# A change to a kernel

A Trainium2 kernel in Tile for eight cores. Each change is traced through the code before it is run; then its result is given, and at the end why.

## The inputs

From the reference program:

~~~python
kernel_name = 'mk_macaron_d1_jaxref_r4_f99b67'
~~~

The reference program's inputs, by name, type and shape, before any split over the cores:

~~~text
L0_attn_x: bfloat16 [4, 1024, 512]
L0_attn_Wq: bfloat16 [512, 512]
L0_attn_bq: bfloat16 [512]
L0_attn_Wk: bfloat16 [128, 512]
L0_attn_bk: bfloat16 [128]
L0_attn_Wv: bfloat16 [128, 512]
L0_attn_bv: bfloat16 [128]
L0_attn_Wo: bfloat16 [512, 512]
L0_attn_bo: bfloat16 [512]
L0_ffn_w_gate_up: bfloat16 [4096, 512]
L0_ffn_w_proj: bfloat16 [512, 2048]
~~~

## The kernel

This version passes the check below.

~~~python
import numpy as np
import ml_dtypes
import concourse.bass as bass
from concourse import mybir
from concourse.masks import make_identity
from concourse.kernels.custom_comms.mesh import (
    tile_mesh_allgather_device,
    tile_mesh_alltoall_device,
)
BF = mybir.dt.bfloat16
F32 = mybir.dt.float32
I32 = mybir.dt.int32
ACT = mybir.ActivationFunctionType
OP = mybir.AluOpType
AX = mybir.AxisListType
G8 = [list(range(8))]
CORES = ("core_a", "core_b", "hbm")
NB = 4
LN_EPS = 1e-5
RMS_EPS = 1.1920928955078125e-07
SQRT_MAGIC = float(0x1FBD1DF5)
EXP_SCALE = 0.25
SUM_MIN, SUM_MAX = 1e-32, 1e36
SHIFT = -26.0
M_BUFS = 3
def input_shard_spec():
    return {
        "L0_attn_x": (None, CORES, None),
        "L0_ffn_w_gate_up": (CORES, None),
        "L0_ffn_w_proj": (None, CORES),
    }
def _tables():
    pos = np.arange(1024, dtype=np.float64)[:, None]
    inv = 1.0 / 10000.0 ** (np.arange(0, 16, 2, dtype=np.float64) / 16)
    ang = pos * inv[None, :]
    c, s = np.cos(ang), np.sin(ang)
    rope = np.concatenate([c, c, -s, s], axis=1).astype(np.float32)
    k = np.arange(128)
    mask = (
        (k[:, None] // 32 == k[None, :] // 32)
        & (k[None, :] % 32 == 0)
        & (k[:, None] % 32 >= 1)
        & (k[:, None] % 32 <= 16)
    ).astype(ml_dtypes.bfloat16)
    return rope, mask
class Model:
    def __init__(self):
        self.pe = self.pool = 0.0
        self.busy = {"act": [], "dve": []}
        self.ready, self.used, self.slots = {}, {}, {}
        self.held = set()
    def hold(self, tile):
        self.held.add(tile[:].tensor.name)
    def drop(self, tile):
        self.held.discard(tile[:].tensor.name)
    def until(self, n):
        return 1e9 if n in self.held else self.used[n]
    def name(self, ap):
        return getattr(getattr(ap, "tensor", None), "name", None)
    def alloc(self, key, bufs, tile):
        n = tile[:].tensor.name
        slots = self.slots.setdefault(key, [])
        if len(slots) < bufs:
            slots.append(n)
            self.used[n] = 0.0
        else:
            old = min(slots, key=self.until)
            slots[slots.index(old)] = n
            self.used[n] = self.used[old]
        self.ready[n] = 0.0
    def free_at(self, key, bufs):
        slots = self.slots.get(key, [])
        return 0.0 if len(slots) < bufs else min(self.until(o) for o in slots)
    def at(self, out, ins):
        t = 0.0
        for a in ins:
            t = max(t, self.ready.get(self.name(a), 0.0))
        return max(t, self.used.get(self.name(out), 0.0) if self.ready.get(self.name(out)) == 0.0 else 0.0)
    def put(self, eng, dur, out, ins):
        t = self.at(out, ins)
        if eng in ("pe", "pool"):
            t = max(t, getattr(self, eng))
            setattr(self, eng, t + dur)
        else:
            iv = self.busy[eng]
            while len(iv) > 60:
                iv.pop(0)
            if iv:
                t = max(t, iv[0][0])
            for a, b in iv:
                if t + dur <= a:
                    break
                t = max(t, b)
            iv.append((t, t + dur))
            iv.sort()
        self.done(t + dur, out, ins)
    def done(self, end, out, ins):
        for a in ins:
            n = self.name(a)
            if n in self.used:
                self.used[n] = max(self.used[n], end + 0.1)
        n = self.name(out)
        if n:
            self.ready[n] = max(self.ready.get(n, 0.0), end + 0.15)
            self.used[n] = max(self.used.get(n, 0.0), end + 0.1)
class Eng:
    def __init__(self, model, eng, real):
        self.model, self.eng, self.real = model, eng, real
    def cost(self, meth, out, ins):
        n = 1
        for d in out.shape[1:]:
            n *= d
        m = 1
        for a in ins:
            k = 1
            for d in a.shape[1:]:
                k *= d
            m = max(m, k)
        if self.eng == "pe":
            return 0.014 + n * 0.00049 if meth == "matmul" else 0.066
        if self.eng == "act":
            return 0.05 + n * 0.00084
        if self.eng == "pool":
            if n == 1:
                return 0.505
            return 0.08 + n * (0.0021 if meth == "tensor_tensor" else 0.0011)
        n = max(n, m)
        bf = all(a.dtype == BF for a in [out, *ins])
        sb = all(a.space != bass.MemoryType.PSUM for a in [out, *ins])
        per = 0.00104
        if bf and meth == "tensor_tensor" and sb:
            per /= 2
        elif bf and meth in ("tensor_copy", "tensor_scalar"):
            per /= 4 if sb else 2
        return 0.09 + n * per
    def __getattr__(self, meth):
        fn = getattr(self.real, meth)
        def call(*args, **kw):
            r = fn(*args, **kw)
            aps = [a for a in [*args, *kw.values()] if hasattr(a, "tensor") and hasattr(a, "shape")]
            out, ins = aps[0], [a for a in aps[1:]]
            self.model.put(self.eng, self.cost(meth, out, ins), out, ins)
            return r
        return call
class Pool:
    def __init__(self, model, real, name, bufs):
        self.model, self.real, self.name, self.bufs = model, real, name, bufs
    def tile(self, shape, dtype, name, tag=None, bufs=None):
        kw = {}
        if tag:
            kw["tag"] = tag
        if bufs:
            kw["bufs"] = bufs
        t = self.real.tile(shape, dtype, name=name, **kw)
        self.model.alloc((self.name, tag or name), bufs or self.bufs, t)
        return t
class NC:
    pass
class Kern:
    def __init__(self, tc, ins, outs):
        self.tc, self.ins, self.out = tc, ins, outs[0]
        self.model = m = Model()
        self.raw = tc.nc
        self.nc = nc = NC()
        nc.inline_tensor, nc.sync = tc.nc.inline_tensor, tc.nc.sync
        nc.tensor = Eng(m, "pe", tc.nc.tensor)
        nc.scalar = Eng(m, "act", tc.nc.scalar)
        nc.vector = Eng(m, "dve", tc.nc.vector)
        nc.gpsimd = Eng(m, "pool", tc.nc.gpsimd)
    def bank_key(self):
        m = self.model
        c = [(m.free_at(("pm", "M"), M_BUFS), "M")]
        if not (self.attending or self.prepared):
            c += [(m.free_at(("pp", t), 1), t) for t in ("S0", "S1")]
            c += [(m.free_at(("pa", "AV"), 1), "AV")]
        return min(c)
    def bank(self, shape, dtype, name):
        tag = self.bank_key()[1]
        pool = {"M": self.pm, "AV": self.pa}.get(tag, self.pp)
        return pool.tile(shape, dtype, name=name, tag=tag)
    def arrives(self, src, dst, dur, barrier=0.8):
        m = self.model
        t = m.at(dst[:], [src[:]])
        t = max(t, m.pool + barrier)
        m.pool = t + 0.1
        m.done(t + 0.1, src[:], [src[:]])
        m.ready[m.name(dst[:])] = t + dur + 1.9
    def setup(self):
        nc, tc, ins, sp = self.nc, self.tc, self.ins, self.sp
        rope_np, mask_np = _tables()
        rope_d = nc.inline_tensor(rope_np, name="rope_tab")
        mask_d = nc.inline_tensor(mask_np, name="mask_tab")
        self.x0 = sp.tile([128, 512], BF, name="x0")
        self.x = sp.tile([128, NB - 1, 512], BF, name="x")
        self.idt = sp.tile([128, 128], BF, name="idt")
        make_identity(self.raw, self.idt[:])
        xin = ins["L0_attn_x"].rearrange("b p d -> p b d")
        gu = ins["L0_ffn_w_gate_up"].rearrange("(c p) d -> p c d", p=128)
        self.wnat = []
        for c in range(4):
            w = self.wk.tile([128, 512], BF, name="wnat", tag="wn", bufs=4)
            nc.sync.dma_start(out=w[:], in_=gu[:, c])
            self.wnat.append(w)
        self.pnat = self.wk.tile([128, 4, 256], BF, name="pnat", tag="p", bufs=5)
        self.raw.gpsimd.dma_start(out=self.x0[:], in_=ins["L0_attn_x"][0])
        self.raw.gpsimd.dma_start(
            out=self.pnat[:], in_=ins["L0_ffn_w_proj"].rearrange("(t p) h -> p t h", p=128)
        )
        nc.sync.dma_start(out=self.x[:], in_=xin[:, 1:4, :])
        self.mask = sp.tile([128, 128], BF, name="mask")
        self.rope = sp.tile([128, 32], F32, name="rope")
        self.bqkv = sp.tile([128, 768], BF, name="bqkv")
        self.bo = sp.tile([128, 512], BF, name="bo")
        self.anat = sp.tile([128, 10, 512], BF, name="anat", tag="big", bufs=2)
        nc.sync.dma_start(
            out=self.anat[:, 0:4, :], in_=ins["L0_attn_Wq"].rearrange("(t p) d -> p t d", p=128)
        )
        nc.sync.dma_start(out=self.anat[:, 4, :], in_=ins["L0_attn_Wk"][:, :])
        nc.sync.dma_start(out=self.anat[:, 5, :], in_=ins["L0_attn_Wv"][:, :])
        nc.sync.dma_start(out=self.bqkv[:, 0:512], in_=ins["L0_attn_bq"][:].partition_broadcast(128))
        nc.sync.dma_start(out=self.bqkv[:, 512:640], in_=ins["L0_attn_bk"][:].partition_broadcast(128))
        nc.sync.dma_start(out=self.bqkv[:, 640:768], in_=ins["L0_attn_bv"][:].partition_broadcast(128))
        nc.sync.dma_start(out=self.bo[:], in_=ins["L0_attn_bo"][:].partition_broadcast(128))
        pid = nc.sync.partition_id()
        nc.sync.dma_start(out=self.rope[:], in_=rope_d[bass.ds(pid * 128, 128), :])
        nc.sync.dma_start(out=self.mask[:], in_=mask_d[:, :])
        nc.sync.dma_start(
            out=self.anat[:, 6:10, :], in_=ins["L0_attn_Wo"].rearrange("(t p) d -> p t d", p=128)
        )
        self.ones = sp.tile([128, 1], BF, name="ones")
        nc.vector.memset(self.ones[:], 1.0)
        self.mhalf = sp.tile([128, 1], F32, name="mhalf")
        nc.vector.memset(self.mhalf[:], -0.5)
        self.send = []
    def send_buffer(self):
        nc = self.nc
        t = self.sp.tile([128, 8, 288], BF, name=f"send{len(self.send)}")
        nc.gpsimd.memset(t[:], 0.0)
        nc.gpsimd.memset(
            t[:, :, 128:256].rearrange("p r (i d) -> p r i d", d=32)[:, :, :, 0:1], 1.0
        )
        nc.gpsimd.memset(t[:, :, 256:257], 1.0)
        nc.gpsimd.memset(
            t[:, :, 0:128].rearrange("p r (i d) -> p r i d", d=32)[:, :, :, 0:1], SHIFT
        )
        self.send.append(t)
    def quant(self, n):
        nc, wk = self.nc, self.wk
        if n < 4:
            w, gs, pat = self.wnat[n][:], (8, 64), "p (g e) -> p g e"
            kw, kg = dict(e=64), None
        else:
            w, gs, pat = self.pnat[:, :, (n - 4) * 128 : (n - 3) * 128], (4, 2, 64), "p (t g e) -> p t g e"
            kw, kg = dict(e=64, g=2), dict(g=2)
        def big(t):
            return t.rearrange(pat, **kw)
        def small(t):
            return t[:].rearrange("p (t g) -> p t g", **kg) if kg else t[:]
        def bc(t):
            v = small(t)
            return v.unsqueeze(len(v.shape)).to_broadcast([128, *gs])
        wv = w.rearrange("p (g e) -> p g e", e=64) if n < 4 else w.rearrange("p t (g e) -> p t g e", e=64)
        pair = wk.tile([128, 2, 512], BF, name="q_aw", tag="p", bufs=5)
        aw, sg = pair[:, 0], pair[:, 1]
        nc.scalar.activation(big(aw), wv, ACT.Abs)
        nc.scalar.activation(big(sg), wv, ACT.Sign)
        ab = wk.tile([128, 8], F32, name="q_ab")
        nc.vector.tensor_reduce(small(ab), big(aw), AX.X, OP.add)
        s = wk.tile([128, 8], BF, name="q_s")
        nc.vector.tensor_scalar(s[:], ab[:], 1.0 / 64, 1e-8, OP.mult, OP.max)
        hs = wk.tile([128, 8], BF, name="q_hs")
        nc.vector.tensor_scalar(hs[:], s[:], 0.5, None, OP.mult)
        two = wk.tile([128, 2, 512], BF, name="q_two", tag="x2n", bufs=3)
        ss, mk = two[:, 0], two[:, 1]
        nc.gpsimd.tensor_tensor(big(ss), big(sg), bc(s), OP.mult)
        nc.vector.tensor_tensor(big(mk), big(aw), bc(hs), OP.is_gt)
        return mk, ss
    def g_weights(self):
        tc, nc = self.tc, self.nc
        q = {n: self.quant(n) for n in range(2)}
        self.wg = [self.sp.tile([128, 8, 512], BF, name=f"wg{c}") for c in range(4)]
        self.wp = [self.sp.tile([128, 8, 512], BF, name=f"wp{c}") for c in range(2)]
        dst = self.wg + self.wp
        with tc.collective(
            replica_groups=G8, shared_outs=[d[:] for d in dst], sems=6, stream="w"
        ) as cc:
            for n in range(6):
                qq = self.wk.tile([128, 512], BF, name="q_q", bufs=3)
                nc.vector.tensor_tensor(qq[:], q[n][0], q[n][1], OP.mult)
                if n + 2 < 6:
                    q[n + 2] = self.quant(n + 2)
                yield Y([qq], m=True)
                ps = self.bank([128, 4, 128], BF, name="tp")
                for k in range(4):
                    nc.tensor.transpose(ps[:, k, :], qq[:, k * 128 : (k + 1) * 128], self.idt[:])
                snd = self.wk.tile([128, 512], BF, name="w_snd", bufs=3)
                nc.scalar.copy(snd[:], ps[:].rearrange("p a b -> p (a b)"))
                cc.remote_dma_broadcast_einops(
                    dst[n][:], snd[:], remote_sem=cc.sems[n], repeat="R p f -> S p R f"
                )
                cc.wait_inc(cc.sems[n], 16, acquire=[dst[n][:]])
                self.arrives(snd, dst[n], 2.9, 0.0)
                arr = self.model.ready
                k0, k1 = dst[n][:].tensor.name, dst[n - 1][:].tensor.name
                if n:
                    arr[k0] = max(arr[k0], arr[k1] + 2.95)
        self.weights_done = True
        self.send_buffer()
    def g_attn_weights(self, lo, hi, at):
        nc, sp = self.nc, self.sp
        yield Y([], at=at)
        for t in range(lo, hi):
            ps = self.bank([128, 4, 128], BF, name="tp")
            for k in range(4):
                nc.tensor.transpose(
                    ps[:, k, :], self.anat[:, t, k * 128 : (k + 1) * 128], self.idt[:]
                )
            dst = (
                self.wqkv[:, :, t * 128 : (t + 1) * 128]
                if t < 6
                else self.wo[:, :, (t - 6) * 128 : (t - 5) * 128]
            )
            nc.scalar.copy(dst, ps[:])
            self.aw += 1
            yield Y([], m=True)
    def rsqrt(self, v, name):
        r = self.st.tile([128, 1], F32, name=name)
        self.nc.gpsimd.tensor_tensor(r[:], v, self.mhalf[:], OP.pow)
        return r[:]
    def ln(self, src):
        nc = self.nc
        st = self.st.tile([128, 6], F32, name="ln_st")
        nc.vector.bn_stats(st[:], src)
        mv = self.st.tile([128, 2], F32, name="ln_mv")
        nc.vector.bn_aggr(mv[:], st[:])
        ve = self.st.tile([128, 1], F32, name="ln_ve")
        nc.vector.tensor_scalar(ve[:], mv[:, 1:2], LN_EPS, None, OP.add)
        return mv, self.rsqrt(ve[:], "ln_r")
    def ln_apply(self, src, mv, r):
        nc = self.nc
        xn = self.wk.tile([128, 512], BF, name="xn")
        nc.vector.tensor_scalar(xn[:], src, mv[:, 0:1], r, OP.subtract, OP.mult)
        return xn
    def transT(self, xn, name):
        nc = self.nc
        ps = self.bank([128, 4, 128], BF, name="tp")
        for k in range(4):
            nc.tensor.transpose(ps[:, k, :], xn[:, k * 128 : (k + 1) * 128], self.idt[:])
        xt = self.wk.tile([128, 4, 128], BF, name=name)
        nc.vector.tensor_copy(xt[:], ps[:])
        return xt
    def g_chunk(self, xt, c, hf, res):
        nc = self.nc
        gu = self.bank([128, 2, 256], F32, name="gu")
        for half in range(2):
            for r in range(2):
                R = hf * 2 + r
                o = gu[:, half, r * 128 : (r + 1) * 128]
                for k in range(4):
                    nc.tensor.matmul(
                        o,
                        lhsT=self.wg[c][:, half * 4 + R, k * 128 : (k + 1) * 128],
                        rhs=xt[:, k, :],
                        start=k == 0,
                        stop=k == 3,
                    )
            if half == 0:
                self.model.hold(gu)
                yield Y([])
                self.model.drop(gu)
        th = self.wk.tile([128, 256], BF, name="th")
        nc.scalar.activation(th[:], gu[:, 0, :], ACT.Tanh, scale=0.5)
        a = self.wk.tile([128, 256], BF, name="a")
        nc.vector.scalar_tensor_tensor(a[:], th[:], 1.0, gu[:, 0, :], OP.add, OP.mult)
        h = self.wk.tile([128, 2, 128], BF, name="h", bufs=16)
        nc.vector.tensor_tensor(h[:].rearrange("p a b -> p (a b)"), a[:], gu[:, 1, :], OP.mult)
        sq = self.wk.tile([128, 2, 128], BF, name="sq", bufs=16)
        nc.gpsimd.tensor_tensor(sq[:], h[:], h[:], OP.mult)
        res.append((c, hf, h, sq))
    def g_ffn_up(self, src, res):
        yield Y([], gate=lambda: self.ffns < 2)
        self.ffns += 1
        mv, r = self.ln(src)
        yield Y([r])
        xn = self.ln_apply(src, mv, r)
        yield Y([xn], m=True)
        xt = self.transT(xn, "xnT")
        for c in range(4):
            for hf in range(2):
                yield Y([xt], m=True, gate=lambda: len(self.wg) > c and self.has(self.wg[c]))
                yield Y([xt, self.wg[c]], m=True)
                yield from self.g_chunk(xt, c, hf, res)
    def g_ffn_down(self, src, dst, res):
        nc = self.nc
        yield Y([], gate=lambda: self.has(self.wp[1]))
        yield Y([*self.wp, res[-3][2]], m=True, gate=lambda: not self.y_busy)
        self.y_busy = True
        y = self.bank([128, 512], F32, name="y")
        self.model.hold(y)
        n = 0
        for c, hf, h, sq in res:
            for r in range(2):
                t = 4 * (hf * 2 + r) + c
                nc.tensor.matmul(
                    y[:],
                    lhsT=h[:, r, :],
                    rhs=self.wp[t % 2][:, t // 2, :],
                    start=n == 0,
                    stop=n == 15,
                )
                n += 1
            if n % 2 == 0:
                yield Y([res[min(n // 2 + 1, 7)][2 if n < 16 else 3]], m=n == 16)
        ss = self.bank([128, 1], F32, name="ss")
        n = 0
        for c, hf, h, sq in res:
            for r in range(2):
                nc.tensor.matmul(
                    ss[:], lhsT=sq[:, r, :], rhs=self.ones[:], start=n == 0, stop=n == 15
                )
                n += 1
        v = self.st.tile([128, 1], F32, name="rms_v")
        nc.vector.tensor_scalar(v[:], ss[:], 4.0 / 2048, 16 * RMS_EPS, OP.mult, OP.add)
        r = self.rsqrt(v[:], "rms_r")
        nc.vector.scalar_tensor_tensor(dst, y[:], r, src, OP.mult, OP.add)
        self.model.drop(y)
        self.ffns -= 1
        self.y_busy = False
    def g_qkv(self, b, x1):
        nc, tc = self.nc, self.tc
        xn = self.ln_apply(x1[:], *self.ln(x1[:]))
        nc.gpsimd.tensor_tensor(self.x2[:, b, :], x1[:], self.bo[:], OP.add)
        yield Y([xn], m=True)
        xt = self.transT(xn, "xnT")
        yield Y([xt, self.wqkv], m=True, gate=lambda: self.aw >= 6)
        snd = self.send[0]
        qk = self.wk.tile([128, 40, 16], F32, name="qk", bufs=1)
        qkf = qk[:].rearrange("p h d -> p (h d)")
        pq = self.bank([128, 512], F32, name="qkv")
        for k in range(4):
            nc.tensor.matmul(
                pq[:], lhsT=xt[:, k, :], rhs=self.wqkv[:, k, 0:512], start=k == 0, stop=k == 3
            )
        nc.vector.tensor_tensor(qkf[:, 0:512], pq[:], self.bqkv[:, 0:512], OP.add)
        pk = self.bank([128, 256], F32, name="qkv2")
        for k in range(4):
            nc.tensor.matmul(
                pk[:], lhsT=xt[:, k, :], rhs=self.wqkv[:, k, 512:768], start=k == 0, stop=k == 3
            )
        nc.vector.tensor_tensor(qkf[:, 512:640], pk[:, 0:128], self.bqkv[:, 512:640], OP.add)
        t1 = self.wk.tile([128, 40, 16], F32, name="t1", bufs=1)
        t2 = self.wk.tile([128, 40, 16], F32, name="t2", bufs=1)
        rp = self.rope
        def bc(lo, hi):
            return rp[:, lo:hi].unsqueeze(1).to_broadcast([128, 40, hi - lo])
        nc.gpsimd.tensor_tensor(t1[:], qk[:], bc(0, 16), OP.mult)
        nc.vector.tensor_tensor(t2[:, :, 0:8], qk[:, :, 8:16], bc(16, 24), OP.mult)
        nc.vector.tensor_tensor(t2[:, :, 8:16], qk[:, :, 0:8], bc(24, 32), OP.mult)
        nc.vector.tensor_tensor(
            snd[:, :, 257:273],
            pk[:, 128:256].rearrange("p (h d) -> p h d", d=16),
            self.bqkv[:, 640:768].rearrange("p (h d) -> p h d", d=16),
            OP.add,
        )
        nc.vector.tensor_tensor(
            snd[:, :, 0:128].rearrange("p r (i d) -> p r i d", d=32)[:, :, :, 1:17],
            t1[:, 0:32, :].rearrange("p (r i) d -> p r i d", i=4),
            t2[:, 0:32, :].rearrange("p (r i) d -> p r i d", i=4),
            OP.add,
        )
        nc.vector.tensor_tensor(
            snd[:, :, 128:256].rearrange("p r (i d) -> p r i d", d=32)[:, :, :, 1:17],
            t1[:, 32:40, :].unsqueeze(2).to_broadcast([128, 8, 4, 16]),
            t2[:, 32:40, :].unsqueeze(2).to_broadcast([128, 8, 4, 16]),
            OP.add,
        )
        yield Y([snd])
        rcv = self.sp.tile([128, 8, 288], BF, name="rcv", bufs=NB)
        tile_mesh_alltoall_device(
            tc, rcv[:], snd[:], "R p S f -> S p R f", replica_groups=G8, stream="a1"
        )
        self.arrives(snd, rcv, 1.64)
        self.rcv[b] = rcv
        yield Y([rcv], m=True, gate=lambda: self.att_done >= b - 1)
    def heads(self, b):
        nc = self.nc
        rcv = self.rcv[b]
        pk = self.bank([128, 8, 128], BF, name="tp")
        for R in range(8):
            nc.tensor.transpose(pk[:, R, :], rcv[:, R, 128:256], self.idt[:])
        kT = self.sp.tile([128, 1024], BF, name="kT", bufs=2)
        nc.vector.tensor_copy(kT[:], pk[:].rearrange("p a b -> p (a b)"))
        pq = self.bank([128, 8, 128], BF, name="tp")
        for R in range(8):
            nc.tensor.transpose(pq[:, R, :], rcv[:, R, 0:128], self.idt[:])
        qr = self.wk.tile([128, 1024], BF, name="qr", bufs=1)
        nc.vector.tensor_copy(qr[:], pq[:].rearrange("p a b -> p (a b)"))
        vv = self.sp.tile([128, 8, 32], BF, name="vv", bufs=2)
        nc.gpsimd.tensor_copy(vv[:], rcv[:, :, 256:288])
        return kT, qr, vv
    def g_prep(self, b):
        nc = self.nc
        kT, qr, vv = self.heads(b)
        hi = self.st.tile([128, 1], F32, name="k_hi")
        lo = self.st.tile([128, 1], F32, name="k_lo")
        df = self.st.tile([128, 1], F32, name="k_df")
        nc.vector.tensor_reduce(hi[:], kT[:], AX.X, OP.max)
        nc.vector.tensor_reduce(lo[:], kT[:], AX.X, OP.min)
        nc.vector.tensor_tensor(df[:], hi[:], lo[:], OP.subtract)
        t = self.wk.tile([128, 1024], BF, name="e_u", bufs=1)
        nc.vector.tensor_scalar(t[:], qr[:], 0.0, df[:], OP.max, OP.mult)
        nc.vector.scalar_tensor_tensor(t[:], qr[:], lo[:], t[:], OP.mult, OP.add)
        s2 = self.wk.tile([128, 1024], BF, name="e_s", bufs=1)
        nc.vector.tensor_tensor(s2[:], t[:], t[:], OP.mult)
        self.prepared = self.prepared or b == 0
        yield Y([s2], m=True)
        qT = self.sp.tile([128, 1024], BF, name="qT", bufs=2)
        for j in range(2):
            sl = slice(j * 512, (j + 1) * 512)
            pe = self.bank([128, 512], F32, name="est")
            nc.tensor.matmul(pe[:], lhsT=self.mask[:], rhs=s2[:, sl], start=True, stop=True)
            y = self.wk.tile([128, 512], I32, name="e_y")
            nc.vector.tensor_scalar(y[:], pe[:].bitcast(I32), 0.5, SQRT_MAGIC, OP.mult, OP.add)
            nc.vector.scalar_tensor_tensor(
                qT[:, sl], y[:].bitcast(F32), -1.0, qr[:, sl], OP.mult, OP.add
            )
        self.kqv[b] = (kT, qT, vv)
    def scores(self, b, qc, kt, pair=None):
        nc, m = self.nc, self.model
        kT, qT, vv = self.kqv[b]
        prs = range(2) if pair is None else [pair]
        ps = {pr: self.pp.tile([128, 2, 512], F32, name="s", tag=f"S{pr}") for pr in prs}
        for pr in prs:
            for i in (2 * pr, 2 * pr + 1):
                self.raw.tensor.matmul(
                    ps[pr][:, i % 2, :],
                    lhsT=kT[32 * i : 32 * i + 32, kt * 128 : (kt + 1) * 128],
                    rhs=qT[32 * i : 32 * i + 32, qc * 512 : (qc + 1) * 512],
                    start=True,
                    stop=True,
                )
        m.put("pe", 0.42, ps[prs[0]][:], [kT[:], qT[:], ps[prs[-1]][:]])
        m.done(m.pe, ps[prs[-1]][:], [])
        p = []
        for pr in prs:
            t = self.wk.tile([128, 2, 512], BF, name="p", bufs=5)
            nc.scalar.activation(t[:], ps[pr][:], ACT.Exp, scale=EXP_SCALE)
            p.append(t)
        return p
    def pv(self, b, kt, p, av, pair=None):
        vv = self.kqv[b][2]
        prs = range(2) if pair is None else [pair]
        for pr in prs:
            for i in (2 * pr, 2 * pr + 1):
                self.raw.tensor.matmul(
                    av[32 * i : 32 * i + 32, :],
                    lhsT=vv[:, kt, :],
                    rhs=p[pr][:, i % 2, :],
                    start=kt == 0,
                    stop=kt == 7,
                )
        self.model.put("pe", 0.37, av[:], [vv[:], *(p[pr][:] for pr in prs)])
    def o_copy(self, av):
        o = self.wk.tile([128, 512], BF, name="o")
        self.nc.vector.tensor_copy(o[:], av[:])
        return o
    def o_norm(self, b, qc, o):
        nc, tc = self.nc, self.tc
        if qc == 0:
            self.snd2 = self.sp.tile([128, 8, 64], BF, name="snd2", bufs=2)
        pt = self.bank([128, 4, 128], BF, name="tpo")
        for j in range(4):
            nc.tensor.transpose(pt[:, j, :], o[:, j * 128 : (j + 1) * 128], self.idt[:])
        pv = pt[:].rearrange("p j (i d) -> p j i d", d=32)
        n = 2 * b + qc
        nc.vector.tensor_copy(
            self.dens[:, n * 16 : n * 16 + 16].rearrange("p (j i) -> p j i", i=4).unsqueeze(3),
            pv[:, :, :, 0:1],
        )
        rc = self.st.tile([128, 4, 4, 1], F32, name="rc")
        nc.vector.reciprocal(rc[:], pv[:, :, :, 0:1])
        nc.vector.tensor_tensor(
            self.snd2[:, qc * 4 : qc * 4 + 4, :].rearrange("p j (i d) -> p j i d", d=16),
            pv[:, :, :, 1:17],
            rc[:].to_broadcast([128, 4, 4, 16]),
            OP.mult,
        )
        if qc == 1:
            rcv2 = self.sp.tile([128, 8, 64], BF, name="rcv2", bufs=NB)
            tile_mesh_alltoall_device(
                tc, rcv2[:], self.snd2[:], "R p S f -> S p R f", replica_groups=G8, stream="a2"
            )
            self.rcv2[b] = rcv2
            self.arrives(self.snd2, rcv2, 0.4)
    def g_check(self):
        nc, tc, st = self.nc, self.tc, self.st
        n = self.dens.shape[1]
        g1 = st.tile([128, n], BF, name="c_lo", bufs=1)
        nc.vector.tensor_scalar(g1[:], self.dens[:], SUM_MIN, None, OP.is_ge)
        g2 = st.tile([128, n], BF, name="c_hi", bufs=1)
        nc.vector.scalar_tensor_tensor(g2[:], self.dens[:], SUM_MAX, g1[:], OP.is_le, OP.mult)
        mine = st.tile([128, 32], BF, name="c_mine", bufs=1)
        g = st.tile([128, 1], BF, name="c_g", bufs=1)
        nc.vector.tensor_reduce(g[:], g2[:], AX.X, OP.min)
        nc.vector.tensor_copy(mine[:], g[:].to_broadcast([128, 32]))
        yield Y([mine])
        every = st.tile([128, 8, 32], BF, name="c_every", bufs=1)
        tile_mesh_allgather_device(
            tc, every[:], mine[:], "R p f -> S p R f", replica_groups=G8, stream="c"
        )
        self.arrives(mine, every, 0.2)
        yield Y([every])
        ok = st.tile([128, 1], BF, name="c_ok", bufs=1)
        nc.vector.tensor_reduce(ok[:], every[:].rearrange("p r f -> p (r f)"), AX.X, OP.min)
        yield Y([ok], m=True)
        ps = self.bank([128, 1], F32, name="count")
        nc.tensor.matmul(ps[0:1, :], lhsT=ok[:], rhs=self.ones[:], start=True, stop=True)
        self.unsafe = st.tile([1, 1], I32, name="unsafe", bufs=1)
        nc.vector.tensor_scalar(self.unsafe[:], ps[0:1, :], -1.0, 128.0, OP.mult, OP.add)
    def exact_batch(self, b):
        nc = self.nc
        self.attending = True
        kT, qr, vv = self.heads(b)
        mx = self.st.tile([128, 32], F32, name="mx", bufs=1)
        for j in range(8):
            for i in range(4):
                ps = self.pp.tile([128, 2, 512], F32, name="full", tag=f"S{i % 2}")
                for h in range(2):
                    nc.tensor.matmul(
                        ps[:, h, :],
                        lhsT=qr[32 * i : 32 * i + 32, j * 128 : (j + 1) * 128],
                        rhs=kT[32 * i : 32 * i + 32, h * 512 : (h + 1) * 512],
                        start=True,
                        stop=True,
                    )
                nc.vector.tensor_reduce(mx[:, j * 4 + i : j * 4 + i + 1], ps[:], AX.XY, OP.max)
        nm = self.wk.tile([128, 8, 4, 32], BF, name="nm", tag="e_u", bufs=1)
        nc.vector.memset(nm[:], 0.0)
        nc.vector.tensor_scalar(
            nm[:, :, :, 0:1],
            mx[:].rearrange("p (j i) -> p j i", i=4).unsqueeze(3),
            -1.0,
            SHIFT,
            OP.mult,
            OP.add,
        )
        pt = self.bank([128, 8, 128], BF, name="tp")
        for j in range(8):
            nc.tensor.transpose(pt[:, j, :], nm[:, j].rearrange("p i d -> p (i d)"), self.idt[:])
        qT = self.sp.tile([128, 1024], BF, name="qT", bufs=2)
        nc.vector.tensor_tensor(qT[:], pt[:].rearrange("p a b -> p (a b)"), qr[:], OP.add)
        self.kqv[b] = (kT, qT, vv)
        for qc in range(2):
            av = self.pa.tile([128, 512], F32, name="av", tag="AV")
            for kt in range(8):
                self.pv(b, kt, self.scores(b, qc, kt), av)
            self.o_norm(b, qc, self.o_copy(av))
        for _ in self.g_tail(b):
            pass
    def g_tail(self, b):
        nc, tc = self.nc, self.tc
        yield Y([self.rcv2[b]], m=True, gate=lambda: self.ffns < 2)
        at = self.transT(self.rcv2[b][:].rearrange("p a b -> p (a b)"), "xnT")
        yield Y([at, self.wo], m=True, gate=lambda: self.aw >= 10)
        ps = self.bank([128, 512], F32, name="wo")
        for k in range(4):
            nc.tensor.matmul(
                ps[:], lhsT=at[:, k, :], rhs=self.wo[:, k, :], start=k == 0, stop=k == 3
            )
        x2n = self.wk.tile([128, 512], F32, name="x2n", tag="x2n", bufs=3)
        x2 = x2n[:]
        nc.vector.tensor_tensor(x2, ps[:], self.x2[:, b, :], OP.add)
        res = []
        yield from self.g_ffn_up(x2, res)
        x3 = self.wk.tile([128, 512], BF, name="x3", bufs=2)
        yield from self.g_ffn_down(x2, x3[:], res)
        yield Y([x3])
        allx = self.sp.tile([128, 8, 512], BF, name="allx", tag="big", bufs=2)
        tile_mesh_allgather_device(
            tc, allx[:], x3[:], "R p f -> S p R f", replica_groups=G8, stream="o"
        )
        self.arrives(x3, allx, 2.9)
        nc.sync.dma_start(out=self.out[b].rearrange("(r p) d -> p r d", p=128), in_=allx[:])
    def g_front(self, b):
        res = []
        x = self.x[:, b - 1, :] if b else self.x0[:]
        yield Y([], at=5.0 + 4.0 * b)
        yield from self.g_ffn_up(x, res)
        x1 = self.wk.tile([128, 512], F32, name="x1")
        yield from self.g_ffn_down(x, x1[:], res)
        yield from self.g_qkv(b, x1)
        yield from self.g_prep(b)
    def g_attention(self):
        prev = None
        pend = []
        for b in range(NB):
            yield Y([], gate=lambda: b in self.kqv and self.scores_free())
            kT, qT, vv = self.kqv[b]
            yield Y([kT, qT, vv])
            self.attending = True
            for qc in range(2):
                av = None
                for kt in range(8):
                    if self.split and prev:
                        p = self.scores(b, qc, kt, 0)
                        pb, pqc, pkt, pp_, pav = prev
                        self.pv(pb, pkt, pp_, pav, 0)
                        yield Y(pp_)
                        p += self.scores(b, qc, kt, 1)
                        self.pv(pb, pkt, pp_, pav, 1)
                    else:
                        p = self.scores(b, qc, kt)
                        if prev:
                            pb, pqc, pkt, pp_, pav = prev
                            self.pv(pb, pkt, pp_, pav)
                    if prev:
                        if pkt == 7:
                            pend.append((pb, pqc, self.o_copy(pav)))
                            if pqc == 1:
                                self.att_done = pb + 1
                    if av is None:
                        av = self.pa.tile([128, 512], F32, name="av", tag="AV")
                    prev = (b, qc, kt, p, av)
                    if pend and kt >= 1:
                        yield Y([pend[0][2]], m=True)
                        self.o_norm(*pend.pop(0))
                    yield Y(p, early=p[:1])
        pb, pqc, pkt, pp_, pav = prev
        self.pv(pb, pkt, pp_, pav)
        o = self.o_copy(pav)
        self.attending = self.prepared = False
        yield Y([o], m=True)
        self.o_norm(pb, pqc, o)
        yield from self.g_check()
    def scores_free(self):
        m = self.model
        return self.attending or all(
            m.free_at(k, 1) < 1e8 for k in (("pp", "S0"), ("pp", "S1"), ("pa", "AV"))
        )
    def has(self, t):
        return self.model.ready[t[:].tensor.name] > 0.0
    def run(self):
        tc, nc = self.tc, self.nc
        with (
            tc.sbuf_pool(name="sp", bufs=1) as sp,
            tc.sbuf_pool(name="wk", bufs=2) as wk,
            tc.sbuf_pool(name="st", bufs=4) as st,
            tc.psum_pool(name="pp", bufs=1) as pp,
            tc.psum_pool(name="pa", bufs=1) as pa,
            tc.psum_pool(name="pm", bufs=M_BUFS) as pm,
        ):
            m = self.model
            self.sp, self.wk, self.st = Pool(m, sp, "sp", 1), Pool(m, wk, "wk", 2), Pool(m, st, "st", 4)
            self.pp, self.pa, self.pm = Pool(m, pp, "pp", 1), Pool(m, pa, "pa", 1), Pool(m, pm, "pm", M_BUFS)
            self.setup()
            self.x2 = self.sp.tile([128, NB, 512], F32, name="x2")
            self.wqkv = self.sp.tile([128, 4, 768], BF, name="wqkv")
            self.wo = self.sp.tile([128, 4, 512], BF, name="wo")
            self.dens = self.sp.tile([128, 16 * 2 * NB], BF, name="dens")
            self.rcv, self.kqv, self.rcv2 = {}, {}, {}
            self.schedule()
            unsafe = self.raw.values_load(self.unsafe[0:1, 0:1], min_val=0, max_val=128)
            with tc.If(unsafe > 0):
                for b in range(NB):
                    self.exact_batch(b)
    def schedule(self):
        m = self.model
        self.wg, self.wp, self.aw = [], [], 0
        self.attending = self.split = self.prepared = False
        self.ffns, self.y_busy, self.att_done = 0, False, 0
        m.pool = 2.5
        for n, w in enumerate([*self.wnat, self.x0, self.pnat, self.x]):
            m.ready[w[:].tensor.name] = 2.3 + 0.72 * n
        m.busy["act"].append((0.0, 1.4))
        self.weights_done = False
        streams = [self.g_weights(), self.g_attention()]
        streams += [self.g_front(0), self.g_attn_weights(0, 6, 16.0)]
        streams += [self.g_front(b) for b in range(1, NB)]
        streams += [self.g_attn_weights(6, 10, 40.0)]
        streams += [self.g_tail(b) for b in (3, 0, 1, 2)]
        state = [[g, Y([])] for g in streams]
        for n, b in enumerate((3, 0, 1, 2)):
            state[n - 4][1] = Y([], gate=lambda b=b: b in self.rcv2)
        def at(y):
            t = max([y.at, *(m.ready[m.name(t if isinstance(t, bass.AP) else t[:])] for t in y.needs)])
            return max(t, self.bank_key()[0]) if y.m else t
        E = mybir.EngineType
        with self.tc.manual_schedule(engines={E.PE, E.Pool, E.DVE, E.Activation}):
            while not self.weights_done:
                self.place(state, at)
        with self.tc.manual_schedule(engines={E.PE, E.Pool}):
            while state:
                self.place(state, at)
    def place(self, state, at):
        m = self.model
        times = [(at(e[1]), e) for e in state if e[1].gate is None or e[1].gate()]
        assert times
        e = next((e for t, e in times if t <= m.pe + 0.1), None)
        self.split = False
        if e is None:
            t, e = min(times, key=lambda te: te[0])
            for o in state:
                if o[1].early and at(Y(o[1].early)) < t - 0.3:
                    e, self.split = o, True
        try:
            e[1] = next(e[0])
        except StopIteration:
            state.remove(e)
class Y:
    def __init__(self, needs, m=False, at=0.0, gate=None, early=None):
        self.needs, self.m, self.at, self.gate, self.early = needs, m, at, gate, early
def kernel(tc, ins, outs):
    Kern(tc, ins, outs).run()
~~~

## The check

Each version is built for the chip and then run in the instruction-level simulator with its race detector on. The run must end, and the outputs must be finite and agree with the reference within bounds. A version can fail by a data race, a semaphore race, a deadlock, NaN or inf, wrong values, a read of memory that it has not written, or a refusal by the build. The simulator fills memory that was never written with NaN and refuses most reads of bytes that still belong to an earlier tile. Tile gives a tile its slot at its first write; tiles of one tag take their slots in the order in which the code first writes them, while other ready work may be reordered; a deadlock over slots is found when the kernel is built. The race detector takes semaphore waits and drains, with what follows from them, as order. Queue order serves between TensorE's matmuls and transposes, except in the row-tile case below; on another engine it does not order a compute instruction's write after an earlier compute instruction's read, whatever the distance. It also counts as data races, when nothing orders them, two engines on one PSUM bank and 32-partition quadrant, reads included; two matmuls from different row tiles of one tiling mode into one bank and quadrant; and two Pool instructions in which different Q7 cores both read or both write the same 16 partitions, the cores being counted from each operand's start partition. A wait on an engine's compute instruction covers its earlier compute instructions. Most reads of SBUF or PSUM bytes last written under another tensor's name are refused, padding included.

## Change 1, to the kernel above

~~~diff
--- before.py
+++ after.py
@@ -522,7 +522,7 @@
             y = self.wk.tile([128, 512], I32, name="e_y")
             nc.vector.tensor_scalar(y[:], pe[:].bitcast(I32), 0.5, SQRT_MAGIC, OP.mult, OP.add)
             nc.vector.scalar_tensor_tensor(
-                qT[:, sl], y[:].bitcast(F32), -1.0, qr[:, sl], OP.mult, OP.add
+                qT[:, sl], y[:].bitcast(F32), 0.0, qr[:, sl], OP.mult, OP.add
             )
         self.kqv[b] = (kT, qT, vv)
     def scores(self, b, qc, kt, pair=None):
~~~

### Trace

1. The diff has one hunk, in `g_prep`. The immediate of the `scalar_tensor_tensor` that writes `qT[:, sl]` goes from -1.0 to 0.0. The tiles stay `y` (I32 [128, 512], read as F32), `qr` (BF) and `qT` (BF). No tag, bank, semaphore, shape or index changes.

2. What did the removed term carry? `pe` is `self.mask` transposed times `s2`. The mask is 1 only where `k[None, :] % 32 == 0`, the blocks agree, and the row offset is 1 to 16. Output rows 0, 32, 64 and 96 therefore hold a sum of sixteen squares, and all other rows hold 0. `y` is the bit pattern halved plus 0x1FBD1DF5, an approximate square root. On zero rows that pattern read as fp32 is about 8e-20, nothing beside a query value. The term mattered only on row 0 of each 32-row head block.

3. What is row 0 of `qr`? `send_buffer` sets `SHIFT` (-26.0) at offset 0 of each query block and 1.0 at offset 0 of each key block. `g_qkv` overwrites only offsets 1:17. After the transposes in `heads`, row 0 of `kT` is 1 and row 0 of `qr` is -26. A score is thus q·k + qT[row 0]. Before the change this was q·k - est - 26; now it is q·k - 26. Rows 17 to 31 remain zero from the memset.

4. Does dropping est change the attention result? Row 0 depends on the query column, and every key sees the same addend. After `ACT.Exp` with `scale=EXP_SCALE`, each weight of one query is multiplied by exp(est/4). Column 256 of the send buffer is 1.0, so `vv` column 0 makes row 0 of each `av` block the sum of the weights. `o_norm` multiplies `pv[:, :, :, 1:17]` by the reciprocal of that sum, and the factor cancels. Trips qc=0 and qc=1, and kt=0, 4 and 7, all use the same `qT` columns per query, so no key tile gets another shift. In exact arithmetic the output is unchanged; est was a guard for range.

5. Can 0.0 times `y` make NaN? That needs `y` to be inf or NaN as fp32. The pattern of a finite non-negative fp32 is below 0x7F800000; half is below 0x3FC00000, plus 0x1FBD1DF5 is below 0x5F7D1DF5, a finite number. The product is 0 and `qT` becomes `qr`. The pair `[128, 512]`, j=0 over 0:512 and j=1 over 512:1024, still covers all 1024 columns.

6. Does range still hold? The exponent is now q·k/4 - 6.5. For q·k near 0, 1024 keys sum to about 1024 × 0.0015 = 1.5, in the middle of 1e-32 to 1e36. fp32 exp overflows near exponent 88, so q·k would have to be about 380; a sum under 1e-32 needs every key of a query near -67 in the exponent. The inputs come from `setup_float32`, whose scales are not printed. `ln_apply` normalises what enters the projections, so only the size of Wq, Wk and the biases could bring such scores. With weights scaled in the usual way for 512 inputs, q and k elements are of order one, and a 16-term product is a few units to a few tens.

7. If a sum did leave the range, `g_check` would find it: `is_ge` and `is_le` on `dens` give 0, the minimum is 0, `unsafe` is above 0, and `exact_batch` recomputes with true maxima. It does not use the changed line; its `qT` is `pt` plus `qr`. Inf or NaN on the way would remain the exposure there, only for the large scores of step 6.

8. Precision: the weights are bf16 in `p`, whose relative rounding does not depend on the shift, and `av` accumulates in fp32. Row 0 was rounded to bf16 before; -26 is exact in bf16. Nothing gets coarser, and `dens` only feeds the range test.

9. Ordering and legality: the instruction keeps its engine and operands, and a constant immediate cannot alter a dependency. An fp32 immediate of 0.0 is legal per the Trainium skill's page on DVE scalar operands. `y` is still written and read, so its `e_y` slots turn over as before, and the `Model` cost ignores the immediate, so the emitted order is the same.

10. Forecast: a pass is expected. The riskiest spot is `ACT.Exp` on scores without the query-dependent guard; the reciprocal in `o_norm` closes the value question and `SHIFT` keeps ordinary scores in range. What remains is overflow if the drawn weights are unusually large.

Verdict before the run: it passes the check (chance of passing: 86 in 100).

### Result

The version produced NaN or inf.

~~~text
concourse.bass_interp.WorkerFailure: Worker process crashed during simulation: 1 (exit code 1), 2 (exit code 1), 3 (exit code 1), 4 (exit code 1), 5 (exit code 1), 6 (exit code 1), 7 (exit code 1), 8 (exit code 1)
Worker 1 raised bass_rust.NonfiniteError: dt.float32@s_1046_set:[[1024, 128], [1, 1024]]_acted has 455 nonfinite elements, 0.347137451171875%
(The other workers' errors are in this exception's `raised`, and on stderr.)
~~~

## Trying a fix

The message reports 455 nonfinite elements in a [128, 1024] fp32 result, 0.347 percent of 131072. "acted" and the shape likely mean `ACT.Exp` in `scores`, on a [128, 2, 512] tile. With `EXP_SCALE` 0.25 and row 0 at -26, its exponent is q·k/4 - 6.5, which overflows fp32 once q·k passes about 381. The immediate 0.0 removed the per-query estimate that kept large scores below that; step 6 took such scores as unlikely. Later cancellation and `exact_batch` cannot help, since the infinity comes first. A repair can give large queries a query-dependent shift before the exponential. A fixed lower `SHIFT` could underflow quiet queries. Adding min(32 - est, 0) in `g_prep` leaves queries with est up to 32 at -26 and restores the guard above that.

~~~diff
--- before.py
+++ after.py
@@ -522,6 +522,9 @@
             y = self.wk.tile([128, 512], I32, name="e_y")
             nc.vector.tensor_scalar(y[:], pe[:].bitcast(I32), 0.5, SQRT_MAGIC, OP.mult, OP.add)
+            self.raw.vector.tensor_scalar(
+                y[:].bitcast(F32), y[:].bitcast(F32), -1.0, 32.0, OP.mult, OP.add
+            )
             nc.vector.scalar_tensor_tensor(
-                qT[:, sl], y[:].bitcast(F32), 0.0, qr[:, sl], OP.mult, OP.add
+                qT[:, sl], y[:].bitcast(F32), 0.0, qr[:, sl], OP.min, OP.add
             )
         self.kqv[b] = (kT, qT, vv)
~~~

Against the passing version no score rises by more than about 32, or 8 in the exponent, and none falls, so sums cannot underflow anew. Rows other than 0 give min(32, 0) = 0 and keep `qr`. The raw vector call leaves the `Model` order alone, and no tile or slot is added. Remaining risks are the in-place write through a bitcast and less headroom, a factor of about 3000, before overflow. Chance of passing: 90 in 100.

The patched version passed the check.

The run confirms that capping the shift removes the overflow on these inputs; it does not show that 32.0 is the needed bound, and the patched version was not run on a chip. The patch cures the fault: the infinities no longer form. It gives up part of the change, since queries with an estimate above 32 are lowered again, by its excess over 32, and it adds a Vector instruction that the `Model` does not count.

## Why change 1 failed

The check fails a version by NaN or inf, and the message shows that this includes an intermediate, even if a later path would replace it. The tensor it names, `s_1046`, carries the name of the tile `s` that `scores` gives to `ACT.Exp`. Before the change, the per-query estimate subtracted in row 0 of `qT` protected the `ACT.Exp` in `scores`.

By the printed code an infinite sum fails `OP.is_le` against `SUM_MAX`, and `exact_batch` recomputes all four batches. That recovery is not run here. If it works as written, the overflow would cost a chip a recomputation rather than a wrong output; no run shown tests this.

The trace in hindsight. Step 6 went wrong. It computed the limit correctly, "about 380", then closed it with "With weights scaled in the usual way for 512 inputs", an assumption that no printed line supports. `ln_apply` bounds the projection input, not Wq, Wk or the biases. Its underflow figure also slips: -67 is q·k/4 before the -6.5 is added, and the full exponent of every key must lie below about -74 for a sum under 1e-32.

The printed code pointed the other way. `g_prep` spends reductions and two mask matmuls, each followed by an approximate square root, per batch on a term that cancels in `o_norm`; its only use is range. `SUM_MAX` and `exact_batch` show that range was a live concern.

Step 7 rightly left the inf "on the way" as an exposure, and step 10 named the right spot, `ACT.Exp`; both took its odds from step 6. `g_check` runs only after attention, while the check stopped here at a nonfinite result of `ACT.Exp`. Step 4's cancellation, and with it step 10's claim that the reciprocal closes the value question, is true only for finite weights. Steps 5 and 8 hold.

To carry over. When a change removes a softmax shift that cancels in the normalisation, bound the raw exponent from known input scales before calling it safe. A later fallback does not help under a check that rejects inf in intermediates.
